# Recurrence burst split into five parts interleaved with the score tiles, with a PSUM bank held across them

A Trainium2 kernel in raw Bass, reviewed for correctness before it was run.

## The reference

~~~python
import numpy as np
import jax
import jax.numpy as jnp
def _softmax(x, axis=-1):
    return jax.nn.softmax(x, axis=axis)
def _gelu(x):
    return jax.nn.gelu(x, approximate=True)
def _silu(x):
    return jax.nn.silu(x)
def _sigmoid(x):
    return jax.nn.sigmoid(x)
def _layernorm(x, axis=-1, eps=1e-05):
    m = jnp.mean(x, axis=axis, keepdims=True)
    v = jnp.var(x, axis=axis, keepdims=True)
    return (x - m) / jnp.sqrt(v + eps)
def _scatter_add(tgt, idx, src, axis=0):
    return tgt.at[idx].add(src)
def _segment_sum(src, seg, n):
    return jax.ops.segment_sum(src, seg, n)
kernel_name = 'mk_seq_preln_d1_jaxref_r4_46ddff'
def setup_inputs(seed: int=0):
    np.random.seed(seed)
    _w = jnp.asarray
    def _L0_attn_setup():
        import jax, jax.numpy as jnp
        import numpy as np
        B, L, D, H = (1, 512, 256, 16)
        d = D // H
        def _forward(x, Wqkv_w, Wqkv_b, out_w, out_b, W_static, Lambda_raw, Gamma, gate_w1, gate_b1, gate_w2, gate_b2):
            Bb, Ll, Dm = x.shape
            Hh = Gamma.shape[0]
            dd = Dm // Hh
            scale = 1.0 / np.sqrt(dd)
            qkv = (x @ Wqkv_w + Wqkv_b).reshape(Bb, Ll, 3, Hh, dd)
            q = jnp.transpose(qkv[:, :, 0], (0, 2, 1, 3))
            k = jnp.transpose(qkv[:, :, 1], (0, 2, 1, 3))
            v = jnp.transpose(qkv[:, :, 2], (0, 2, 1, 3))
            scores = jnp.einsum('bhid,bhjd->bhij', q, k) * scale
            causal_mask = jnp.triu(jnp.full((Ll, Ll), -10000.0, dtype=scores.dtype), 1)
            attn = jax.nn.softmax(scores + causal_mask, axis=-1)
            y_softmax = jnp.einsum('bhij,bhjd->bhid', attn, v)
            retention = 1.0 - jax.nn.sigmoid(Lambda_raw)
            k_stp = k * scale
            def step(state, inp):
                q_t, k_t, v_t = inp
                hebbian = v_t[..., :, None] * k_t[..., None, :]
                state = retention * state + Gamma * hebbian
                y_t = jnp.einsum('bhij,bhj->bhi', W_static + state, q_t)
                return (state, y_t)
            state0 = jnp.zeros((Bb, Hh, dd, dd), x.dtype)
            qT = jnp.moveaxis(q, 2, 0)
            kT = jnp.moveaxis(k_stp, 2, 0)
            vT = jnp.moveaxis(v, 2, 0)
            _, ys = jax.lax.scan(step, state0, (qT, kT, vT))
            y_stp = jnp.moveaxis(ys, 0, 2)
            g = jax.nn.gelu(x @ gate_w1 + gate_b1, approximate=False)
            alpha = jax.nn.sigmoid(g @ gate_w2 + gate_b2)
            alpha = jnp.transpose(alpha, (0, 2, 1))[..., None]
            y = alpha * y_softmax + (1.0 - alpha) * y_stp
            y = jnp.transpose(y, (0, 2, 1, 3)).reshape(Bb, Ll, Dm)
            return y @ out_w + out_b
        key = jax.random.key(seed)
        ks = jax.random.split(key, 8)
        s = 1.0 / np.sqrt(D)
        return {'x': jax.random.normal(ks[0], (B, L, D), jnp.float32), 'Wqkv_w': jax.random.normal(ks[1], (D, 3 * D), jnp.float32) * s, 'Wqkv_b': jnp.zeros((3 * D,), jnp.float32), 'out_w': jax.random.normal(ks[2], (D, D), jnp.float32) * s, 'out_b': jnp.zeros((D,), jnp.float32), 'W_static': jnp.zeros((H, d, d), jnp.float32), 'Lambda_raw': jax.random.uniform(ks[3], (H, d, d), jnp.float32, -3.0, 3.0), 'Gamma': jax.random.uniform(ks[4], (H, d, d), jnp.float32, -0.5 / np.sqrt(d), 0.5 / np.sqrt(d)), 'gate_w1': jax.random.normal(ks[5], (D, D // 2), jnp.float32) * s, 'gate_b1': jnp.zeros((D // 2,), jnp.float32), 'gate_w2': jax.random.normal(ks[6], (D // 2, H), jnp.float32) * (1.0 / np.sqrt(D // 2)), 'gate_b2': jnp.zeros((H,), jnp.float32)}
    _L0_attn_in = _L0_attn_setup()
    def _L0_ffn_setup():
        import jax, jax.numpy as jnp
        import numpy as np
        FP8_MAX = 448.0
        def quant_fp8(x):
            amax = jnp.max(jnp.abs(x)).astype(jnp.float32)
            scale = jnp.minimum(FP8_MAX / jnp.maximum(amax, 1e-12), FP8_MAX)
            x_fp8 = jnp.clip(x * scale, -FP8_MAX, FP8_MAX).astype(jnp.float8_e4m3fn)
            return (x_fp8, 1.0 / scale)
        key = jax.random.key(seed)
        k1, k2, k3 = jax.random.split(key, 3)
        B, S, IN, OUT = (4, 2048, 256, 256)
        input = jax.random.normal(k1, (B, S, IN), dtype=jnp.float32)
        bound = 1.0 / np.sqrt(IN)
        weight = jax.random.uniform(k2, (OUT, IN), dtype=jnp.float32, minval=-bound, maxval=bound)
        bias = jax.random.uniform(k3, (OUT,), dtype=jnp.float32, minval=-bound, maxval=bound)
        return {'input': input, 'weight': weight, 'bias': bias}
    _L0_ffn_in = _L0_ffn_setup()
    _d = {'L0_attn_x': _L0_attn_in['x'], 'L0_attn_Wqkv_w': _L0_attn_in['Wqkv_w'], 'L0_attn_Wqkv_b': _L0_attn_in['Wqkv_b'], 'L0_attn_out_w': _L0_attn_in['out_w'], 'L0_attn_out_b': _L0_attn_in['out_b'], 'L0_attn_W_static': _L0_attn_in['W_static'], 'L0_attn_Lambda_raw': _L0_attn_in['Lambda_raw'], 'L0_attn_Gamma': _L0_attn_in['Gamma'], 'L0_attn_gate_w1': _L0_attn_in['gate_w1'], 'L0_attn_gate_b1': _L0_attn_in['gate_b1'], 'L0_attn_gate_w2': _L0_attn_in['gate_w2'], 'L0_attn_gate_b2': _L0_attn_in['gate_b2'], 'L0_ffn_weight': _L0_ffn_in['weight'], 'L0_ffn_bias': _L0_ffn_in['bias']}
    _x0 = _d['L0_attn_x']
    _d['L0_attn_x'] = jax.random.normal(jax.random.fold_in(jax.random.key(seed), 1), (1, 4096, 256), dtype=_x0.dtype)
    del _x0
    return _d
def reference(L0_attn_x, L0_attn_Wqkv_w, L0_attn_Wqkv_b, L0_attn_out_w, L0_attn_out_b, L0_attn_W_static, L0_attn_Lambda_raw, L0_attn_Gamma, L0_attn_gate_w1, L0_attn_gate_b1, L0_attn_gate_w2, L0_attn_gate_b2, L0_ffn_weight, L0_ffn_bias):
    def _L0_attn_ref(x, Wqkv_w, Wqkv_b, out_w, out_b, W_static, Lambda_raw, Gamma, gate_w1, gate_b1, gate_w2, gate_b2):
        import jax, jax.numpy as jnp
        import numpy as np
        B, L, D, H = (1, 512, 256, 16)
        d = D // H
        def _forward(x, Wqkv_w, Wqkv_b, out_w, out_b, W_static, Lambda_raw, Gamma, gate_w1, gate_b1, gate_w2, gate_b2):
            Bb, Ll, Dm = x.shape
            Hh = Gamma.shape[0]
            dd = Dm // Hh
            scale = 1.0 / np.sqrt(dd)
            qkv = (x @ Wqkv_w + Wqkv_b).reshape(Bb, Ll, 3, Hh, dd)
            q = jnp.transpose(qkv[:, :, 0], (0, 2, 1, 3))
            k = jnp.transpose(qkv[:, :, 1], (0, 2, 1, 3))
            v = jnp.transpose(qkv[:, :, 2], (0, 2, 1, 3))
            scores = jnp.einsum('bhid,bhjd->bhij', q, k) * scale
            causal_mask = jnp.triu(jnp.full((Ll, Ll), -10000.0, dtype=scores.dtype), 1)
            attn = jax.nn.softmax(scores + causal_mask, axis=-1)
            y_softmax = jnp.einsum('bhij,bhjd->bhid', attn, v)
            retention = 1.0 - jax.nn.sigmoid(Lambda_raw)
            k_stp = k * scale
            def step(state, inp):
                q_t, k_t, v_t = inp
                hebbian = v_t[..., :, None] * k_t[..., None, :]
                state = retention * state + Gamma * hebbian
                y_t = jnp.einsum('bhij,bhj->bhi', W_static + state, q_t)
                return (state, y_t)
            state0 = jnp.zeros((Bb, Hh, dd, dd), x.dtype)
            qT = jnp.moveaxis(q, 2, 0)
            kT = jnp.moveaxis(k_stp, 2, 0)
            vT = jnp.moveaxis(v, 2, 0)
            _, ys = jax.lax.scan(step, state0, (qT, kT, vT))
            y_stp = jnp.moveaxis(ys, 0, 2)
            g = jax.nn.gelu(x @ gate_w1 + gate_b1, approximate=False)
            alpha = jax.nn.sigmoid(g @ gate_w2 + gate_b2)
            alpha = jnp.transpose(alpha, (0, 2, 1))[..., None]
            y = alpha * y_softmax + (1.0 - alpha) * y_stp
            y = jnp.transpose(y, (0, 2, 1, 3)).reshape(Bb, Ll, Dm)
            return y @ out_w + out_b
        return _forward(x, Wqkv_w, Wqkv_b, out_w, out_b, W_static, Lambda_raw, Gamma, gate_w1, gate_b1, gate_w2, gate_b2)
    def _L0_ffn_ref(input, weight, bias):
        import jax, jax.numpy as jnp
        import numpy as np
        FP8_MAX = 448.0
        def quant_fp8(x):
            amax = jnp.max(jnp.abs(x)).astype(jnp.float32)
            scale = jnp.minimum(FP8_MAX / jnp.maximum(amax, 1e-12), FP8_MAX)
            x_fp8 = jnp.clip(x * scale, -FP8_MAX, FP8_MAX).astype(jnp.float8_e4m3fn)
            return (x_fp8, 1.0 / scale)
        prev_shape = input.shape
        x2d = input.reshape(-1, weight.shape[1])
        w_fp8, w_scale = quant_fp8(weight)
        x_fp8, x_scale = quant_fp8(x2d)
        acc = jnp.matmul(x_fp8.astype(jnp.float32), w_fp8.astype(jnp.float32).T)
        out2d = (acc * (x_scale * w_scale) + bias).astype(jnp.bfloat16)
        out = out2d.reshape(*prev_shape[:-1], weight.shape[0]).astype(input.dtype)
        return out
    x = L0_attn_x
    x = x + _L0_attn_ref(_layernorm(x, axis=-1), L0_attn_Wqkv_w, L0_attn_Wqkv_b, L0_attn_out_w, L0_attn_out_b, L0_attn_W_static, L0_attn_Lambda_raw, L0_attn_Gamma, L0_attn_gate_w1, L0_attn_gate_b1, L0_attn_gate_w2, L0_attn_gate_b2)
    x = x + _L0_ffn_ref(_layernorm(x, axis=-1), L0_ffn_weight, L0_ffn_bias)
    return x
_drawn_inputs = setup_inputs
def setup_inputs(seed=0):
    import zlib
    import numpy as np
    out = dict(_drawn_inputs(seed))
    spreads = {'L0_attn_Wqkv_b': (0.0, 0.1),
     'L0_attn_out_b': (0.0, 0.1),
     'L0_attn_W_static': (0.0, 0.1),
     'L0_attn_gate_b1': (0.0, 0.653),
     'L0_attn_gate_b2': (0.0, 0.567)}
    factors = {}
    for name, (base, spread) in spreads.items():
        noise = np.random.default_rng([zlib.crc32(name.encode()), seed]).standard_normal(out[name].shape)
        drawn = base * np.exp(spread * noise) if base else spread * noise
        out[name] = jnp.asarray(drawn.astype(out[name].dtype))
    for name, factor in factors.items():
        out[name] = (out[name] * factor).astype(out[name].dtype)
    return out
~~~

## The kernel before

This version passed the check below.

Parts that the change does not touch are left out, as marked.

~~~python
from contextlib import ExitStack
import concourse.bass as bass
from concourse import mybir
F32 = mybir.dt.float32
BF16 = mybir.dt.bfloat16
F16 = mybir.dt.float16
I32 = mybir.dt.int32
ALU = mybir.AluOpType
ACT = mybir.ActivationFunctionType
AX = mybir.AxisListType
P = 128
T, D, H = 4096, 256, 16
HD = D // H
CH = 512
NCH = T // CH
TPC = CH // P
NT = T // P
GH = 4
NG = H // GH
HALF = 2
HPH = H // HALF
GATE = D // 2
VW = 32
VN = HD + 1
SPLIT_Q = (0, 0, 1)
SPLIT_K = (0, 1, 0)
KS = len(SPLIT_Q) * HD
KR = KS + 2
SIDES = 2
SIDE = P // SIDES
PAIRS = GH // SIDES
GAIN = 64.0
SHIFT_UNIT = 2.0 ** 15
SCALE = HD ** -0.5
SCORE_SCALE = SCALE / GAIN ** 2
MASKED = -10000.0 / SCORE_SCALE
EPS = 1e-5
# ... lines 38 to 40 left out
EXPONENT_BITS = 0x7F800000
ORDER = (3, 4, 5, 6, 7, 2, 1, 0)
FIRST = 5
FIRST_USERS = 3
LONG_END = 1 + max(s for s in range(NCH) if ORDER[s] >= FIRST)
KEY_TILES = tuple(TPC * (c + 1) for c in ORDER)
TILE_AT = tuple(sum(KEY_TILES[:s]) for s in range(NCH))
TILES = sum(KEY_TILES)
MAXES = tuple(GH * TPC * (c + 1) for c in ORDER)
MAX_AT = tuple(sum(MAXES[:s]) for s in range(NCH))
N_MAX = sum(MAXES)
ITEMS = [(s, n) for s in range(NCH) for n in range(MAXES[s])]
AHEAD = MAXES[0] + MAXES[1]
SHIFT_LEAD = 1
OUT_LEAD = 2
STEP4 = 4
BLOCKS = CH // STEP4
LAGS = STEP4 - 1
LAG_SEGMENTS = ((0, 0), (1, 0), (2, 0), (1, 1), (2, 1), (2, 2))
LAG_PARTS = ((0, 1), (1, 3))
LAG_COLS = len(LAG_SEGMENTS) * BLOCKS
Q_PAD = CH + STEP4
UNITS = 64
SWEEP = 16
N_SWEEPS = UNITS // SWEEP
BATCH = 4
N_BATCHES = UNITS // BATCH
SWEEP_BATCHES = SWEEP // BATCH
PERIOD = TILES // N_BATCHES
LAST_PERIOD = 8
SCAN_AT, SCALE_AT, BURST_AT, KQ_AT, LAG_AT = 1, 1, 6, 2, 3
P_SLOTS = 3
S_BANKS = 3
M_BANKS = 4
O_BANK = S_BANKS + M_BANKS
TILE_ORDER = "SUMMSSMMSV"
RING = 2 * BATCH
PAIR = CH // 2
UNITS_PER_CHUNK = 7
STORES_PER_CHUNK = 16 * (3 + 2 + NG)
LOADS_PER_CHUNK = 16 * (1 + NG)
N_WEIGHTS = 13
PAD = 1024
STACK_LOADS = SIDES * len(SPLIT_K)
SHIFTED = 16 * 2 * SIDES
FIRST_USE = {0: "first", 2: "long", 3: "rest"}
LOADS = {
    "q3": ((3,), TILE_AT[1], 30 - TILES),
    "q4": ((4,), TILE_AT[2], 42 - TILES),
    "k_first": (range(FIRST), TILE_AT[FIRST_USERS], 64 - TILES),
    "v_first": (range(FIRST), TILE_AT[FIRST_USERS], 70 - TILES),
    "q5": ((5,), TILE_AT[3], 72 - TILES),
    "q6": ((6,), TILE_AT[4], 92 - TILES),
    "k_long": (range(FIRST, NCH), TILE_AT[LONG_END], 122 - TILES),
    "v_long": (range(FIRST, NCH), TILE_AT[LONG_END], 128 - TILES),
    "q7": ((7,), TILE_AT[LONG_END], 130 - TILES),
    "k_rest": (range(FIRST), TILES, 1),
    "v_rest": (range(FIRST), TILES, 7),
    "q2": ((2,), TILES, 20), "q1": ((1,), TILES, 26), "q0": ((0,), TILES, 32),
}
EARLY = [name for name in LOADS if LOADS[name][2] < 0]
LATER = [name for name in LOADS if LOADS[name][2] >= 0]
def transfers(name):
    return 1 if name[0] == "v" else STACK_LOADS
def max_item(s, n):
    c = ORDER[s]
    side, n = 1 - n % SIDES, n // SIDES
    pair, j, blk = n // (TPC * (c + 1)), n // (c + 1) % TPC, n % (c + 1)
    return pair, side, j, blk, CH if blk < c else (j + 1) * P
def recurrence_steps(last):
    period = LAST_PERIOD if last else PERIOD
    at = {}
    def add(t, *step):
        at.setdefault(t, []).append(step)
    for B in range(N_BATCHES):
        t = period * B
        for k in range(BATCH):
            if not (last and B + 2 >= N_BATCHES):
                add(t + k, "v_load", 0, BATCH * (B + 2) + k)
            if not (last and B + 1 >= N_BATCHES):
                add(t + SCALE_AT + k, "scale", 0, BATCH * (B + 1) + k)
        add(t + SCAN_AT, "scan", 0, B)
        add(t + BURST_AT, "burst", 0, B)
    for b in range(1, N_SWEEPS + (0 if last else 1)):
        add(period * (SWEEP_BATCHES * b - 4) + KQ_AT, "kq_load", 0, b)
        for part in range(len(LAG_PARTS)):
            add(period * (SWEEP_BATCHES * b - 2) + LAG_AT + part, "lag", 0, b, part)
    return at
def first_steps():
    loads = [("load", 0, name, n) for name in EARLY for n in range(transfers(name))]
    steps = [("load_units", 0, 0)] + [x for x in loads if x[2] not in (f"q{ORDER[0]}", "k_first")]
    release = None
    for s, n in ITEMS[:AHEAD]:
        steps.append(("max", 0, s, n))
        if release and n == 8:
            steps.append(release)
            for part in range(len(LAG_PARTS)):
                steps += [("lag", 0, 0, part, 2), ("lag_evac", 0, 0, part, 2)]
        if n == MAXES[s] - 1:
            steps += [("fold", 0, s), ("shift_turn", 0, s, s)]
            release = ("shift_split", 0, s, s)
    if release not in steps:
        steps.append(release)
    steps += [("scale", 0, n) for n in range(BATCH)]
    return steps
def group_steps(last):
    steps, turns, pending, evacuations = [], [], [], []
    todo = [(0,) + x for x in ITEMS[AHEAD:]] + ([] if last else [(1,) + x for x in ITEMS[:AHEAD]])
    used = 0
    recurrence = recurrence_steps(last)
    def next_bank():
        nonlocal used
        used += 1
        return (used - 1) % S_BANKS
    def maximum():
        d, s, n = todo.pop(0)
        steps.append(("max", d, s, n))
        if n == MAXES[s] - 1:
            steps.append(("fold", d, s))
            turns.append([SHIFT_LEAD, "shift_turn", "shift_split", d, s])
    def turn():
        if turns and turns[0][0] > 0:
            turns[0][0] -= 1
        elif turns:
            _, into, out_of, d, s = turns.pop(0)
            bank = next_bank()
            steps.extend([(into, d, s, bank), (out_of, d, s, bank)])
    def values():
        s, kt = pending.pop(0)
        steps.append(("values", 0, s, kt))
        if kt == KEY_TILES[s] - 1:
            steps.append(("out_evac", 0, s))
            turns.append([OUT_LEAD, "out_turn", "out_norm", 0, s])
    def recurrent(t, kinds):
        for step in recurrence.get(t, ()):
            if step[0] in kinds:
                steps.append(step)
    def contract(t):
        for step in recurrence.get(t, ()):
            if step[0] in ("burst", "lag"):
                bank = next_bank()
                steps.append(step + (bank,))
                evacuations.append((step[0] + "_evac",) + step[1:] + (bank,))
    for s in range(NCH):
        for kt in range(KEY_TILES[s]):
            t = TILE_AT[s] + kt
            for d, names in ((0, LATER), (1, [] if last else EARLY)):
                for name in names:
                    n = t - LOADS[name][2] - d * TILES
                    if 0 <= n < transfers(name):
                        steps.append(("load", d, name, n))
            h = 0
            for kind in TILE_ORDER:
                if kind == "S":
                    steps.append(("scores", 0, s, kt, h, next_bank()))
                    h += 1
                elif kind == "M" and todo:
                    maximum()
                elif kind == "V":
                    if pending:
                        values()
                    contract(t)
                elif kind == "U":
                    steps.extend(evacuations)
                    evacuations.clear()
                    recurrent(t, ("kq_load", "v_load", "scan", "scale"))
            turn()
            pending.append((s, kt))
    assert not todo and max(recurrence) < TILES
    values()
    steps.extend(evacuations)
    while turns:
        turns[0][0] = 0
        turn()
    return steps
def turn_numbers(steps):
    turns = [x[:3] for x in steps if x[0] in ("shift_turn", "out_turn")]
    return {x: n for n, x in enumerate(turns)}
def emptied_before(steps, tail):
    found, before = {}, dict(tail)
    counts = {"exp": 0, "turn": 0, "burst": 0, "lag": 0}
    for x in steps:
        if x[0] == "scores":
            kind, bank, fills, empties = "exp", x[5], True, True
        elif x[0] in ("shift_turn", "out_turn"):
            kind, bank, fills, empties = "turn", x[3], True, True
        elif x[0] in ("burst", "burst_evac"):
            kind, bank, fills, empties = "burst", x[3], x[0] == "burst", x[0] == "burst_evac"
        elif x[0] in ("lag", "lag_evac"):
            kind, bank, fills, empties = "lag", x[4], x[0] == "lag", x[0] == "lag_evac"
        else:
            continue
        if fills:
            found[x[:{"exp": 5, "lag": 4}.get(kind, 3)]] = before.get(bank)
        if empties:
            before[bank] = (kind, counts[kind])
            counts[kind] += 1
    return found, {bank: (kind, n - counts[kind]) for bank, (kind, n) in before.items()}
FIRST_STEPS, STEPS, LAST_STEPS = first_steps(), group_steps(False), group_steps(True)
FIRST_TURNS, STEP_TURNS, LAST_TURNS = turn_numbers(FIRST_STEPS), turn_numbers(STEPS), turn_numbers(LAST_STEPS)
FIRST_LAGS = len(LAG_PARTS)
STEP_LAGS = FIRST_LAGS * N_SWEEPS
STEP_TAIL = emptied_before(STEPS, {})[1]
FIRST_EMPTIED = emptied_before(FIRST_STEPS, {})[0]
STEP_EMPTIED = emptied_before(STEPS, STEP_TAIL)[0]
LAST_EMPTIED = emptied_before(LAST_STEPS, STEP_TAIL)[0]
def preln_attention_ffn_kernel(nc, x, wqkv, bqkv, out_w, out_b, w_static, lam, gamma, gate_w1,
                               gate_b1, gate_w2, gate_b2, ffn_wt, ffn_b, out):
    ctx = ExitStack()
    with ctx:
        def sb(name, shape, dt=F32, where=ctx):
            return where.enter_context(nc.sbuf_tensor(name, shape, dt))
        def sem(name):
            return ctx.enter_context(nc.semaphore(name))
        PS = ctx.enter_context(nc.psum_tensor("PS", [P, 8, CH], F32))
        qk_parts = nc.dram_tensor("qk_parts", [2, 2 * D, T], F16).ap()
        qkv_t = nc.dram_tensor("qkv_t", [3 * D, T], F32).ap()
        v_rows = nc.dram_tensor("v_rows", [NG, P, NT, GH * VN], F32).ap()
        y_soft = nc.dram_tensor("y_soft", [NG, T, GH * HD], F32).ap()
        y_stp_t = nc.dram_tensor("y_stp_t", [HALF, P, PAD + T], F32).ap()
        ident = sb("ident", [P, P])
# ... lines 262 to 267 left out
        same_head = sb("same_head", [P, HPH])
        decay = sb("decay", [P, STEP4, HALF * HD])
        gain = sb("gain", [P, STEP4, HALF * HD])
        static_j = sb("static_j", [P, HALF, P])
        carry = sb("carry", [P, HALF * HD])
# ... lines 273 to 351 left out
        with pro:
# ... lines 353 to 382 left out
            with nc.Block() as block:
                @block.sync
                def _(sp):
# ... lines 386 to 388 left out
                    def store(it, par):
# ... lines 390 to 394 left out
                        for n, made in enumerate([high_done, low_done]):
                            sp.wait_ge(made, it * 2 + par + 1)
                            sp.sem_inc(beats, 1)
                            sp.dma_start(qk_parts[n, :, rows].rearrange("(u p) t -> p u t", p=P),
                                         parts[:, par, n, :, :]).then_inc(stored[par], 16)
                        sp.wait_ge(vrow_evac, it * 4 + par * 2 + 4)
                        for g in range(NG):
# ... lines 402 to 408 left out
                    for half in range(2):
                        for to, of in ((ident_sides, ident_bf), (mask_qk_sides, mask_qk), (mask_kq_sides, mask_kq)):
                            for side in range(SIDES):
                                sp.dma_start(to[side * SIDE:(side + 1) * SIDE, half, :],
                                             of[half * SIDE:(half + 1) * SIDE, :]).then_inc(sides_made, 16)
                    with sp.Fori(0, NCH // 2 - 1) as it:
                        for par in range(2):
# ... lines 416 to 441 left out
                def _(pool):
# ... lines 443 to 476 left out
                    power(2)
                    pool.memset(sum_e[:, :, :, :, :], 0.0).then_inc(weights_made, 1)
                    pool.memset(decay_x[:, :, :].rearrange("p s (u x) -> p (s u) x", u=BATCH)[:, :, 0], 0.0)\
                        .then_inc(weights_made, 1)
# ... lines 481 to 487 left out
                    for c1 in range(3, NCH + 1):
                        power(c1)
                        if c1 - 3 < TPC:
# ... lines 491 to 495 left out
                            for d in range(LAGS):
                                pool.tensor_tensor(
                                    lag_sum[:, d].rearrange("p f (c k v) -> p (f c) k v", c=n_c, k=TPC)[:, :, k, :],
                                    heads, by_unit((d - 1) % STEP4, k), ALU.mult).then_inc(weights_made, 1)
                @block.tensor
                def _(pe):
# ... lines 502 to 517 left out
                    def project(it, par):
                        pe.wait_ge(xnt_evac, it * 4 + par * 2 + 4)
                        for u in range(UNITS_PER_CHUNK):
                            pe.wait_ge(proj_evac, it * 14 + par * 7 + (u + 5 if u < 3 else u + 4 if u > 3 else 4))
                            for c in range(HALF):
                                w = wqkv_sb[:, c, u * P:(u + 1) * P] if u < 6 else w1_sb[:, c, :]
# ... lines 524 to 526 left out
                    def turn_back(it, par):
                        pe.wait_ge(proj_evac, it * 14 + par * 7 + 13)
                        for half in range(HALF):
                            pe.wait_ge(vrow_evac, it * 4 + par * 2 + half + 2)
                            for j in range(TPC):
                                mm = pe.transpose(PS[:, 7, j * P:(j + 1) * P],
# ... lines 533 to 552 left out
                def _(act):
# ... lines 554 to 587 left out
                    def rows_and_logits(it, par):
                        for half in range(HALF):
                            act.wait_ge(vrow_ready, it * 4 + par * 2 + half + 1)
                            act.activation(vaug[:, par, :, half * HPH:(half + 1) * HPH, 0:HD],
                                           PS[:, 7, :].rearrange("p (j h d) -> p j h d", j=TPC, h=HPH),
# ... lines 593 to 615 left out
                def _(dve):
# ... lines 617 to 636 left out
                    def split(it, par):
                        c1 = it * 2 + par + 1
                        dve.wait_ge(proj_evac, it * 14 + par * 7 + 11)
                        dve.wait_ge(stored[par], it * STORES_PER_CHUNK + STORES_PER_CHUNK)
                        dve.tensor_copy(parts[:, par, 0], proj[:, par, 0:4]).then_inc(high_done, 1)
                        dve.wait_ge(high_done, c1)
                        dve.tensor_tensor(parts[:, par, 1], proj[:, par, 0:4], parts[:, par, 0], ALU.subtract)\
# ... lines 644 to 724 left out
        with att:
# ... lines 726 to 746 left out
            with nc.Block() as block:
                @block.sync
                def _(sp):
# ... lines 750 to 783 left out
                    def load_v_exp(g, n):
# ... lines 785 to 787 left out
                        sp.dma_start(v_exp[:, n % RING], v.rearrange("(h i) t -> h i t", i=HD)[:, i, :]
                                     .unsqueeze(1).broadcast_to([HPH, HD, CH])).then_inc(vexp_loaded[n % RING], 16)
                    def walk(group, steps, turns, turns_before, last):
                        for step in steps:
                            kind, g, s = step[0], group + step[1], step[2]
# ... lines 793 to 802 left out
                            elif kind == "kq_load":
                                sp.wait_ge(burst_done, g * N_BATCHES + SWEEP_BATCHES * s - SWEEP_BATCHES + 2)
                                sp.sem_inc(beats, 1)
                                sp.wait_ge(lag_weighted, g * (LAGS * N_SWEEPS) + LAGS * s + 1)
                                sp.sem_inc(beats, 1)
                                load_kq(g + s // N_SWEEPS, s % N_SWEEPS)
# ... lines 809 to 845 left out
                def _(pool):
                    def columns(B):
                        first = (B // SWEEP_BATCHES % HALF) * HD + B % SWEEP_BATCHES * BATCH
                        return slice(first, first + BATCH)
                    def by_lag(rows, lag):
                        steps = rows.rearrange("p (c e) -> p e c", e=STEP4)
                        return steps[:, 0:LAGS - lag], steps[:, lag:LAGS]
                    def lag_slots(tile, lag):
                        at = [n for n, (_, d) in enumerate(LAG_SEGMENTS) if d == lag]
                        return tile[:, at[0] * BLOCKS:(at[-1] + 1) * BLOCKS].rearrange("p (e c) -> p e c", c=BLOCKS)
                    def lag_products_of(g, b):
                        pool.wait_ge(kq_loaded[b % 2], g * 64 + 32 * (b // 2) + 32)
                        pool.wait_ge(lag_ready, g * STEP_LAGS + len(LAG_PARTS) * b + 1)
                        for lag in range(LAGS):
                            earlier, _ = by_lag(k_rows[:, b % 2], lag)
                            _, now = by_lag(q_rows[:, b % 2, 1:1 + CH], lag)
                            pool.tensor_tensor(lag_slots(kq, lag), earlier, now, ALU.mult).then_inc(lag_products, 1)
                    def lag_values(g, b):
                        n1 = g * N_SWEEPS + b + 1
                        pool.wait_ge(vch_loaded, n1 * 16)
                        pool.wait_ge(lag_emptied, g * STEP_LAGS + len(LAG_PARTS) * (b + 1) + STEP_LAGS)
                        for lag in range(LAGS):
                            earlier, _ = by_lag(v_chan, lag)
                            part = lag_slots(lags[:, b % 2], lag)
                            pool.tensor_tensor(part, part, earlier, ALU.mult).then_inc(lag_weighted, 1)
                        pool.wait_ge(lag_weighted, n1 * LAGS + 1)
                        total = lags[:, b % 2, BLOCKS:LAGS * BLOCKS]
                        pool.tensor_tensor(total, total, lags[:, b % 2, LAGS * BLOCKS:5 * BLOCKS], ALU.add)\
                            .then_inc(lag_summed, 1)
                        pool.wait_ge(lag_summed, n1 * 2 - 1)
                        total = lags[:, b % 2, 2 * BLOCKS:LAGS * BLOCKS]
                        pool.tensor_tensor(total, total, lags[:, b % 2, 5 * BLOCKS:LAG_COLS], ALU.add).then_inc(lag_summed, 1)
                    def products(g, B):
                        b = B // SWEEP_BATCHES
                        if B % SWEEP_BATCHES == 0:
                            pool.wait_ge(kq_loaded[b % 2], g * 64 + 32 * (b // 2) + 32)
                        for n in range(BATCH * B, BATCH * (B + 1)):
                            pool.wait_ge(vexp_loaded[n % RING], g * (16 * UNITS // RING) + 16 * (n // RING) + 16)
                            pool.tensor_tensor(v_exp[:, n % RING], v_exp[:, n % RING], k_rows[:, b % 2], ALU.mult)\
                                .then_inc(u_made, 1)
                    def block_sums(g, B):
                        n1 = g * N_BATCHES + B + 1
                        own = sums[:, B % 2]
                        for k in range(0, BATCH, 2):
                            slot = BATCH * (B % 2) + k
                            pool.wait_ge(u_scaled, g * UNITS + BATCH * B + k + 2)
                            pool.tensor_tensor(pairs[:, B % 2, k:k + 2], pairs[:, B % 2, k:k + 2],
                                               v_exp[:, slot:slot + 2, 1:CH:2], ALU.add).then_inc(pair_made, 1)
                        pool.wait_ge(carried, n1)
                        pool.sem_inc(beats, 1)
                        pool.tensor_copy(own[:, :, 0], carry[:, columns(B)]).then_inc(sums_made, 1)
                        pool.wait_ge(pair_made, n1 * 2)
                        pool.sem_inc(beats, 1)
# ... lines 899 to 904 left out
                    def weigh(g, B):
                        pool.wait_ge(scanned, g * N_BATCHES + B + 1)
                        pool.sem_inc(beats, 1)
                        pool.tensor_copy(carry[:, columns(B)], ends[:, B % 2, :, BLOCKS]).then_inc(carried, 1)
                        pool.wait_ge(burst_done, g * N_BATCHES + B + 1)
                        q = q_rows[:, B // SWEEP_BATCHES % 2].rearrange("p (c e) -> p c e", e=STEP4)
                        for k in range(BATCH):
                            pool.tensor_tensor(state[:, B % 2, k].rearrange("p (c e) -> p c e", e=STEP4),
                                               ends[:, B % 2, k].unsqueeze(2).broadcast_to([P, BLOCKS + 1, STEP4]), q,
                                               ALU.mult).then_inc(weighed, 1)
                    def group_batches(g, last):
                        for B in range(N_BATCHES):
# ... lines 917 to 940 left out
                def _(pe):
                    def max_scores(g, s, n):
# ... lines 943 to 958 left out
                        mm.then_inc(max_ready, 1)
                    def add_mask(bank, side, mask):
                        rows = slice(side * SIDE, (side + 1) * SIDE)
                        for half in range(2):
                            mm = pe.matmul(bank, ident_sides[rows, half, :], mask[rows, half, :], start=False, stop=(half == 1))
                        return mm
                    def wait_emptied(group, before, turns_before):
                        kind, n = before
                        lags_before = FIRST_LAGS if turns_before else 0
                        if kind == "exp":
                            pe.wait_ge(exp_done, group * GH * TILES + n + GH * TILES + 1)
                        elif kind == "turn":
                            pe.wait_ge(turn_emptied, group * len(STEP_TURNS) + turns_before + n + len(STEP_TURNS) + 1)
                        elif kind == "lag":
                            pe.wait_ge(lag_emptied, group * STEP_LAGS + lags_before + n + STEP_LAGS + 1)
                        else:
                            pe.wait_ge(burst_emptied, group * N_BATCHES + n + N_BATCHES + 1)
                    def scores(g, s, kt, h, bank):
                        c = ORDER[s]
                        pair, side = h // SIDES, h % SIDES
                        rows = slice(side * SIDE, side * SIDE + KR)
                        r = max(kt - TPC * c, 0)
                        if kt == 0 and h == 0:
                            pe.wait_ge(shift_loaded[s % 2], g * (SHIFTED * NCH // 2) + SHIFTED * (s // 2 + 2))
                        keys = K_first if s < FIRST_USERS and kt < FIRST * TPC else K_st
                        mm = pe.matmul(PS[:, bank, 0:CH - r * P], keys[rows, pair, kt * P:(kt + 1) * P],
                                       Q_st[rows, c, pair, r * P:CH], start=True, stop=(kt < TPC * c))
                        if kt >= TPC * c:
                            mm = add_mask(PS[:, bank, 0:P], side, mask_kq_sides)
                        mm.then_inc(scores_ready, 1)
                    def values(g, s, kt):
                        c = ORDER[s]
                        tile = TILE_AT[s] + kt
                        r = max(kt - TPC * c, 0)
                        if kt == 0:
                            pe.wait_ge(out_evacuated, g * NCH + s + 1)
                            if s in FIRST_USE:
                                pe.wait_ge(loaded["v_" + FIRST_USE[s]], g * 16 + 16)
                        v = V_first if s < FIRST_USERS and kt < FIRST * TPC else V_g
                        pe.wait_ge(exp_done, g * GH * TILES + GH * (tile + 1) + GH * TILES)
                        for h in range(GH):
                            mm = pe.matmul(PS[h * VW:h * VW + VN, O_BANK, r * P:CH], v[:, kt, h * VN:(h + 1) * VN],
                                           probs[:, tile % P_SLOTS, h, 0:CH - r * P],
                                           start=(kt == 0), stop=(kt == KEY_TILES[s] - 1))
                        mm.then_inc(values_done, 1)
                    def lag(g, b, part, bank):
                        pe.wait_ge(lag_products, g * (LAGS * N_SWEEPS) + LAGS * b + LAG_PARTS[part][1])
                        first = LAG_PARTS[part][0]
                        at = 0
                        for d in range(first, LAG_PARTS[part][1]):
                            cols = [n for n, x in enumerate(LAG_SEGMENTS) if x[1] == d]
                            width = len(cols) * BLOCKS
                            mm = pe.matmul(PS[:, bank, at:at + width], lag_sum[:, d, b % HALF, :],
                                           kq[:, cols[0] * BLOCKS:cols[0] * BLOCKS + width], start=True, stop=True)
                            at += width
                        mm.then_inc(lag_ready, 1)
                    def burst(g, B, bank):
                        b, q = B // SWEEP_BATCHES, B % SWEEP_BATCHES
                        half = b % HALF
                        def rows(e):
                            return PS[e * VW:(e + 1) * VW, bank, 0:BLOCKS]
                        if q == 0:
                            pe.wait_ge(lag_summed, g * (2 * N_SWEEPS) + 2 * b + 2)
                        pe.wait_ge(weighed, g * UNITS + BATCH * B + BATCH + 2 * BATCH)
                        now = q_rows[:, b % 2, 1:1 + CH].rearrange("p (c e) -> p e c", e=STEP4)
                        for e in range(STEP4):
                            pe.matmul(rows(e), static_j[:, half, q * VW:(q + 1) * VW], now[:, e], start=True, stop=False)
                        for e in range(LAGS):
                            pe.matmul(rows(e), ident[:, q * VW:(q + 1) * VW], lags[:, b % 2, e * BLOCKS:(e + 1) * BLOCKS],
                                      start=False, stop=False)
                        for k in range(BATCH):
                            own = state[:, B % 2, k]
                            for e in range(STEP4):
                                first = 1 + e if e < LAGS else 0
                                mm = pe.matmul(rows(e), sum_e[:, half, q * BATCH + k, e, :],
                                               own[:, 1 + e:1 + e + STEP4 * (BLOCKS - 1) + 1:STEP4],
                                               start=False, stop=(k == BATCH - 1))
                        mm.then_inc(burst_done, 1)
                    def walk(group, steps, emptied, turns_before):
                        for step in steps:
                            kind, g, s = step[0], group + step[1], step[2]
                            if kind == "max":
                                max_scores(g, s, step[3])
                            elif kind == "scores":
                                wait_emptied(group, emptied[step[:5]], turns_before)
                                scores(g, s, step[3], step[4], step[5])
                            elif kind == "values":
                                values(g, s, step[3])
                            elif kind == "burst":
                                wait_emptied(group, emptied[step[:3]], turns_before)
                                burst(g, s, step[3])
                            elif kind == "lag":
                                if emptied[step[:4]]:
                                    wait_emptied(group, emptied[step[:4]], turns_before)
                                lag(g, s, step[3], step[4])
                            elif kind == "shift_turn":
                                pe.wait_ge(folded, g * NCH + s + 1)
                                if emptied[step[:3]]:
                                    wait_emptied(group, emptied[step[:3]], turns_before)
                                pe.transpose(PS[0:GH * TPC, step[3], 0:P], neg_max[:, s % 2, :], ident[:, :])\
                                    .then_inc(shift_turned, 1)
                            elif kind == "out_turn":
                                pe.wait_ge(out_evacuated, g * NCH + s + 2)
                                wait_emptied(group, emptied[step[:3]], turns_before)
                                for j in range(TPC):
                                    mm = pe.transpose(PS[:, step[3], j * P:(j + 1) * P], o_t[:, s % 2, j * P:(j + 1) * P],
                                                      ident[:, :])
                                mm.then_inc(out_turned, 1)
                    walk(0, FIRST_STEPS, FIRST_EMPTIED, 0)
                    pe.wait_ge(ones_ready, 6)
                    pe.wait_ge(turn_emptied, len(STEP_TURNS) + len(FIRST_TURNS))
                    pe.wait_ge(lag_emptied, STEP_LAGS + FIRST_LAGS)
                    with pe.Fori(0, NG - 1) as group:
                        walk(group, STEPS, STEP_EMPTIED, len(FIRST_TURNS))
                    walk(NG - 1, LAST_STEPS, LAST_EMPTIED, len(FIRST_TURNS))
                @block.scalar
                def _(act):
                    def walk(g, steps):
                        for step in steps:
                            kind, s = step[0], step[2]
                            if kind == "scores":
                                tile, h = TILE_AT[s] + step[3], step[4]
                                r = max(step[3] - TPC * ORDER[s], 0)
                                if h == 0:
# ... lines 1083 to 1087 left out
                            elif kind == "scale":
                                col = (s // SWEEP % HALF) * HD + s % SWEEP
                                B = s // BATCH
                                act.wait_ge(u_made, g * UNITS + s + 1)
                                if s % BATCH == 0 and steps is not FIRST_STEPS:
                                    act.wait_ge(sums_made, g * (2 * N_BATCHES) + 2 * B)
                                act.activation(pairs[:, B % 2, s % BATCH, :], v_exp[:, s % RING, 0:CH:2], ACT.Identity,
                                               scale=decay[:, 0, col:col + 1]).then_inc(u_scaled, 1)
                            elif kind == "lag_evac":
                                part = step[3]
                                width = LAG_COLS // len(LAG_PARTS)
                                act.wait_ge(lag_ready, g * STEP_LAGS + len(LAG_PARTS) * s + part + 2)
                                if part == 0 and steps is not FIRST_STEPS:
                                    act.wait_ge(burst_done, g * N_BATCHES + SWEEP_BATCHES * (s - 1) + 2)
                                act.activation(lags[:, s % 2, part * width:(part + 1) * width], PS[:, step[4], 0:width],
                                               ACT.Identity).then_inc(lag_emptied, 1)
# ... lines 1104 to 1107 left out
                            elif kind == "burst_evac":
                                act.wait_ge(burst_done, g * N_BATCHES + s + 3)
                                act.wait_ge(stp_stored[s % 2], g * (16 * N_BATCHES // 2) + 16 * (s // 2) + 16)
                                act.activation(stp_sb[:, s % 2], PS[:, step[3], 0:BLOCKS], ACT.Identity).then_inc(burst_emptied, 1)
                    walk(0, FIRST_STEPS)
                    with act.Fori(0, NG - 1) as group:
# ... lines 1114 to 1116 left out
                def _(dve):
                    def walk(group, steps):
                        for step in steps:
                            kind, g, s = step[0], group + step[1], step[2]
                            if kind == "max":
# ... lines 1122 to 1128 left out
                                dve.tensor_reduce(pmax[:, s % 2, pair * TPC + j:GH * TPC:PAIRS * TPC, blk],
                                                  PS[:, bank:bank + SIDES, 0:width], AX.X, ALU.max).then_inc(max_done, 1)
                            elif kind == "fold":
                                dve.wait_ge(max_done, g * (N_MAX // SIDES) + (MAX_AT[s] + MAXES[s] + M_BANKS) // SIDES)
# ... lines 1133 to 1154 left out
                            elif kind == "scan":
                                dve.wait_ge(sums_made, g * (2 * N_BATCHES) + 2 * s + 4)
                                dve.wait_ge(weighed, g * UNITS + BATCH * s + BATCH)
                                dve.wait_ge(carried, g * N_BATCHES + s - 1 + HALF * HD // BATCH)
                                dve.tensor_tensor_scan(ends[:, s % 2].rearrange("p u x -> p (u x)"),
# ... lines 1160 to 1169 left out
        with fin:
# ... lines 1171 to 1215 left out
            with nc.Block() as block:
# ... lines 1217 to 1345 left out
                def _(dve):
                    def by_head(rows):
                        return rows.rearrange("p j (h i) -> p j h i", h=HPH)
                    def recurrence(par, half):
                        return PS[:, 2 * par + half, :].rearrange("p (j i h) -> p j h i", j=TPC, i=HD)
                    def difference(it, par):
# ... lines 1352 to 1438 left out
def kernel(L0_attn_x, L0_attn_Wqkv_w, L0_attn_Wqkv_b, L0_attn_out_w, L0_attn_out_b, L0_attn_W_static,
# ... lines 1440 to 1464 left out
    args = {n: nc.dram_tensor(n, a.shape, F32, kind="ExternalInput").ap() for n, a in inputs.items()}
    out = nc.dram_tensor("out", [T, D], F32, kind="ExternalOutput").ap()
# ... lines 1467 to 1470 left out
~~~

## The change

The recurrence's burst was one block of 23 matmuls at the end of a tile, during which TensorE fed no scores to ScalarE. The change cuts it into five parts: the static and lag terms first, then one part per unit. The parts are issued at three new "R" places per tile, so score and max matmuls run between them. The burst's bank is kept out of the three-bank rotation while its parts are pending, and each unit's part waits only for its own weighed state.

~~~diff
--- before.py
+++ after.py
@@ -72,9 +72,10 @@
 P_SLOTS = 3
 S_BANKS = 3
 M_BANKS = 4
 O_BANK = S_BANKS + M_BANKS
-TILE_ORDER = "SUMMSSMMSV"
+TILE_ORDER = "SUMMRSSRMMRSV"
+BURST_PARTS = 1 + BATCH
 RING = 2 * BATCH
 PAIR = CH // 2
 UNITS_PER_CHUNK = 7
 STORES_PER_CHUNK = 16 * (3 + 2 + NG)
@@ -146,12 +147,15 @@
 def group_steps(last):
     steps, turns, pending, evacuations = [], [], [], []
     todo = [(0,) + x for x in ITEMS[AHEAD:]] + ([] if last else [(1,) + x for x in ITEMS[:AHEAD]])
     used = 0
+    held, parts = [], []
     recurrence = recurrence_steps(last)
     def next_bank():
         nonlocal used
         used += 1
+        while (used - 1) % S_BANKS in held:
+            used += 1
         return (used - 1) % S_BANKS
     def maximum():
         d, s, n = todo.pop(0)
         steps.append(("max", d, s, n))
@@ -176,12 +180,22 @@
             if step[0] in kinds:
                 steps.append(step)
     def contract(t):
         for step in recurrence.get(t, ()):
-            if step[0] in ("burst", "lag"):
+            if step[0] == "lag":
                 bank = next_bank()
                 steps.append(step + (bank,))
                 evacuations.append((step[0] + "_evac",) + step[1:] + (bank,))
+            elif step[0] == "burst":
+                held.append(next_bank())
+                parts.extend([step + (held[0], part) for part in range(BURST_PARTS)])
+    def burst_part():
+        if parts:
+            step = parts.pop(0)
+            steps.append(step)
+            if not parts:
+                evacuations.append(("burst_evac",) + step[1:4])
+                held.clear()
     for s in range(NCH):
         for kt in range(KEY_TILES[s]):
             t = TILE_AT[s] + kt
             for d, names in ((0, LATER), (1, [] if last else EARLY)):
@@ -199,8 +213,10 @@
                 elif kind == "V":
                     if pending:
                         values()
                     contract(t)
+                elif kind == "R":
+                    burst_part()
                 elif kind == "U":
                     steps.extend(evacuations)
                     evacuations.clear()
                     recurrent(t, ("kq_load", "v_load", "scan", "scale"))
@@ -224,9 +240,9 @@
             kind, bank, fills, empties = "exp", x[5], True, True
         elif x[0] in ("shift_turn", "out_turn"):
             kind, bank, fills, empties = "turn", x[3], True, True
         elif x[0] in ("burst", "burst_evac"):
-            kind, bank, fills, empties = "burst", x[3], x[0] == "burst", x[0] == "burst_evac"
+            kind, bank, fills, empties = "burst", x[3], x[0] == "burst" and x[4] == 0, x[0] == "burst_evac"
         elif x[0] in ("lag", "lag_evac"):
             kind, bank, fills, empties = "lag", x[4], x[0] == "lag", x[0] == "lag_evac"
         else:
             continue
@@ -1011,30 +1027,32 @@
                             mm = pe.matmul(PS[:, bank, at:at + width], lag_sum[:, d, b % HALF, :],
                                            kq[:, cols[0] * BLOCKS:cols[0] * BLOCKS + width], start=True, stop=True)
                             at += width
                         mm.then_inc(lag_ready, 1)
-                    def burst(g, B, bank):
+                    def burst(g, B, bank, part):
                         b, q = B // SWEEP_BATCHES, B % SWEEP_BATCHES
                         half = b % HALF
                         def rows(e):
                             return PS[e * VW:(e + 1) * VW, bank, 0:BLOCKS]
+                        if part > 0:
+                            k = part - 1
+                            pe.wait_ge(weighed, g * UNITS + BATCH * B + k + 1 + 2 * BATCH)
+                            own = state[:, B % 2, k]
+                            for e in range(STEP4):
+                                mm = pe.matmul(rows(e), sum_e[:, half, q * BATCH + k, e, :],
+                                               own[:, 1 + e:1 + e + STEP4 * (BLOCKS - 1) + 1:STEP4],
+                                               start=False, stop=(k == BATCH - 1))
+                            if k == BATCH - 1:
+                                mm.then_inc(burst_done, 1)
+                            return
                         if q == 0:
                             pe.wait_ge(lag_summed, g * (2 * N_SWEEPS) + 2 * b + 2)
-                        pe.wait_ge(weighed, g * UNITS + BATCH * B + BATCH + 2 * BATCH)
                         now = q_rows[:, b % 2, 1:1 + CH].rearrange("p (c e) -> p e c", e=STEP4)
                         for e in range(STEP4):
                             pe.matmul(rows(e), static_j[:, half, q * VW:(q + 1) * VW], now[:, e], start=True, stop=False)
                         for e in range(LAGS):
                             pe.matmul(rows(e), ident[:, q * VW:(q + 1) * VW], lags[:, b % 2, e * BLOCKS:(e + 1) * BLOCKS],
                                       start=False, stop=False)
-                        for k in range(BATCH):
-                            own = state[:, B % 2, k]
-                            for e in range(STEP4):
-                                first = 1 + e if e < LAGS else 0
-                                mm = pe.matmul(rows(e), sum_e[:, half, q * BATCH + k, e, :],
-                                               own[:, 1 + e:1 + e + STEP4 * (BLOCKS - 1) + 1:STEP4],
-                                               start=False, stop=(k == BATCH - 1))
-                        mm.then_inc(burst_done, 1)
                     def walk(group, steps, emptied, turns_before):
                         for step in steps:
                             kind, g, s = step[0], group + step[1], step[2]
                             if kind == "max":
@@ -1044,10 +1062,11 @@
                                 scores(g, s, step[3], step[4], step[5])
                             elif kind == "values":
                                 values(g, s, step[3])
                             elif kind == "burst":
-                                wait_emptied(group, emptied[step[:3]], turns_before)
-                                burst(g, s, step[3])
+                                if step[4] == 0:
+                                    wait_emptied(group, emptied[step[:3]], turns_before)
+                                burst(g, s, step[3], step[4])
                             elif kind == "lag":
                                 if emptied[step[:4]]:
                                     wait_emptied(group, emptied[step[:4]], turns_before)
                                 lag(g, s, step[3], step[4])
~~~

## The check

The check is the build for the chip, then a run in the instruction-level simulator with its race detector on. The run must end, and the outputs must be finite and agree with the reference within bounds. The ways it can end:

A. it passes
B. a data race: two accesses to the same memory (SBUF, PSUM or DRAM) that nothing orders, a PSUM bank conflict among them
C. a semaphore race: a wait that different increments can meet, or an increment or clear that is not ordered with a wait and can change what the wait sees
D. deadlock or hang: instructions wait on each other for ever, whether the build finds the cycle, the simulator stops, or the run times out
E. NaN or inf turns up in an output or on the way
F. wrong values: finite, but they differ from the reference by more than the check allows
G. a read of memory that was never written or still holds another tile's data, or an access out of bounds
H. the build refuses the kernel: no space, an operand or instruction that the hardware rules do not allow, or a check of the builder such as low-precision accumulation
I. the chip stops the program with an error

## The review, before the run

**Riskiest: the burst's PSUM bank between its last part and its evacuation.** TensorE fills bank h and ScalarE empties it at `burst_evac`. `held` should keep every other user out until then. However, `burst_part` runs `held.clear()` when the last part is appended, while the evacuation is only queued and is emitted at the next "U".

Take a burst contracted at "V" of tile t.
- In `"SUMMRSSRMMRSV"`, parts 0 to 2 go to tile t+1. Parts 3 and 4 go to the first two R places of t+2.
- `burst_evac` follows the first S of t+3.
- Without turns, `next_bank` is called 4 + 3 = 7 times while h is held. It yields h+1, h+2, h+1, h+2, h+1, h+2, h+1.
- After the clear, the last S of t+2 gets h+2 and the first S of t+3 gets h, ahead of U.
- One turn in the held window shifts the parity, and the last S of t+2 gets h instead.
- In the old order at most a turn and one S came between the fill and U, so three banks sufficed.

`emptied_before` does not repair this. A burst fill leaves `before[h]` at the older emptier, so the intruder's wait is already met. Burst 0 (t = 6) is overwritten by the scores of tile 9. ScalarE then evacuates raw scores as recurrence output, which is finite but wrong. That case is ordered: scores, `scores_ready`, exp, then the evacuation on the same engine.

**When the intruder is a turn.** PERIOD is 144 // 16 = 9, so bursts are contracted at 9B+6.
- Output turns come two tiles after TILE_AT[s+1]: 18, 38, 62, 90, 122, 134, 142.
- Shift turns come at 24, 52, 84, 96, 104, 108, 124.
- Burst 6 has t = 60, and the turn at 62 falls at the end of t+2 with no earlier turn in the window. `out_turn` therefore takes h. Burst 14 (t = 132, turn 134) repeats this.
- Tile 63 issues S into h+1, then `burst_evac` on h, then S into h+2 and S into h.
- For that last S, `before[h]` went from ("turn", n) to ("burst", 6), so TensorE waits on `burst_emptied` and not on `turn_emptied`.

The reader of the turned tile, `out_norm`, sits in left-out lines. `turn_emptied` is one ordered count for both kinds of turn, and ScalarE has only four hidden lines there, so VectorE is the likely reader. Its read of h is then unordered against TensorE's new scores.

The max path does not close the gap. The first max pair of tile 63 waits for a reduction from tile 62 that precedes `out_norm` in VectorE's order. `out_norm` and `burst_evac` are also two engines on one bank with no order between them. The Trainium skill's page "PSUM — Partial Sum Buffer" lists two engines on the same bank and quadrant, reads included, as a collision.

**Checked and found safe.**
- `weighed`: part k waits for 64g + 4B + k + 1 + 8. The last part's value equals the old wait.
- `burst_done`: still one increment per burst, on part 4, so `state`, `lags` and `q_rows` are released only after their last read.
- Part 0 keeps the `lag_summed` wait. Only its first matmuls set `start=True`, and unit 3 closes each group with `stop`.
- Lag banks: lags are contracted at 3 and 4 modulo the period and bursts at 6, so no lag falls in a held window.
- Deadlock: burst waits move later in TensorE's order. `weigh` B needs bursts only through B-2, and `kq_load` needs bursts already issued.
- Tail: burst 15 is contracted at tile 141 and its parts end in tile 143. Its evacuation is emitted after the loop.
- Max banks 3 to 6 and the output bank 7 are untouched. Key slices `[:3]` and `[1:4]` fit the longer tuples.

The place deserving least trust is `held.clear()` in `burst_part`. The bank should stay held until the evacuation is emitted. Overwritten bursts make the values wrong in any case, but the unordered VectorE read at burst 6 should be reported during the run, before outputs are compared.

A 3%, B 54%, C 2%, D 2%, E 1%, F 36%, G 1%, H 1%, I 0%.

Forecast: B.

## The result

The version failed with a data race.

~~~text
PsumBankConflict: PSUM bank conflict (core 0): Activation READ(PS) and the earlier DVE READ(PS) both use PSUM bank 0, partitions 0-31, and nothing orders them: the earlier instruction is DVE instruction #382 and engine Activation is only synchronized with DVE instructions through #378. Two engines may not access one 2048-byte PSUM bank within the same 32-partition quadrant at the same time, reads included and whether or not their bytes overlap (here partitions 0-127 on DVE and 0-127 on Activation): the bank is one single-ported RAM per partition and the hardware does not arbitrate. On trn2 the NEFF runs to completion and NRT reports TRAINIUM_NC_ERROR_TYPE_PSUM_COLLISION (NRT_EXEC_COMPLETED_WITH_ERR, code 1004), a colliding read can return corrupted data and a colliding Activation or DVE write is mostly dropped; measured for every pairing of a PE write, an Activation read or write and a DVE read or write in one block, clean across quadrants and across banks. Order the two with a semaphore wait, or put them on different banks. (neuron-cc's scheduler fences such pairs, in a pass concourse does not run; Tile serializes the accesses to each PSUM bank.)
Prior Instruction I-19692 : DVE TensorTensor wait:S[denom_ready]>=R[DVE_tmp_19240] out=[dt.float32@y_sb_set:[[512, 128], [1, 256]]] in=[dt.float32@PS_set:[[4096, 128], [32, 16], [1, 16]], dt.float32@rden_set:[[32, 128], [1, 16], [0, 16]]] op=AluOpType.mult  update:S[turn_emptied]++1
Current Instruction I-15580 : ACT Activation wait:S[stp_stored0]>=R[Activation_tmp_15577] out=[dt.float32@stp_sb_set:[[256, 128], [1, 128]]] in=[dt.float32@PS_set:[[4096, 128], [1, 128]], 0, 1, 0] func=ActivationFunctionType.Identity  update:S[burst_emptied]++1
~~~

## The repair

A later version passed the same check. Against the failing version:

~~~diff
--- before.py
+++ after.py
@@ -188,19 +188,18 @@
             elif step[0] == "burst":
                 held.append(next_bank())
                 parts.extend([step + (held[0], part) for part in range(BURST_PARTS)])
     def burst_part():
         if parts:
             step = parts.pop(0)
             steps.append(step)
             if not parts:
                 evacuations.append(("burst_evac",) + step[1:4])
-                held.clear()
     for s in range(NCH):
         for kt in range(KEY_TILES[s]):
             t = TILE_AT[s] + kt
             for d, names in ((0, LATER), (1, [] if last else EARLY)):
                 for name in names:
                     n = t - LOADS[name][2] - d * TILES
                     if 0 <= n < transfers(name):
                         steps.append(("load", d, name, n))
             h = 0
@@ -212,18 +211,20 @@
                     maximum()
                 elif kind == "V":
                     if pending:
                         values()
                     contract(t)
                 elif kind == "R":
                     burst_part()
                 elif kind == "U":
                     steps.extend(evacuations)
+                    if "burst_evac" in [x[0] for x in evacuations]:
+                        held.clear()
                     evacuations.clear()
                     recurrent(t, ("kq_load", "v_load", "scan", "scale"))
             turn()
             pending.append((s, kt))
     assert not todo and max(recurrence) < TILES
     values()
     steps.extend(evacuations)
     while turns:
         turns[0][0] = 0
~~~

## Which parts matter

Each of these was run through the same check:

- only the part of the repair at lines 221 to 221 (from `evacuations.clear()`) of the failing version: failed with a data race, as before

## Why

**Cause.** In `burst_part`, the last part runs two things together:

`evacuations.append(("burst_evac",) + step[1:4])`
`held.clear()`

The bank goes back to `next_bank` while its evacuation is still only queued. `burst_evac` enters the step list at the next "U", after the first S of the following tile.

**How the message arises.** The loop's bursts are contracted at tile 9B+6, so burst 6 falls at tile 60. The earlier calls count as follows:
- 61 tiles of four scores: 244;
- six earlier bursts, each one call and three skips of its held bank: 24;
- turns at tiles 18, 24, 38 and 52: 4;
- lags at tiles 21, 22, 57 and 58: 4.

The sum is 276, and 276 % 3 = 0, so burst 6 holds bank 0.

Parts 0 to 2 go into tile 61. Parts 3 and 4 go to the first two R places of tile 62, where bank 0 is released. With h = 0, the seven scores inside the window take banks 1, 2, 1, 2, 1, 2, 1. The last S of tile 62 takes bank 2. The output turn due at the end of tile 62 then gets bank 0.

TensorE may write there. `emptied_before` leaves `before[0]` at an older emptier until `burst_evac`, so that wait is already met. VectorE then reads bank 0 in `out_norm`. In tile 63 ScalarE reads it in `burst_evac`, which waits on `burst_done` and `stp_stored` and on nothing that VectorE signals after `out_norm`.

The message agrees:
- the VectorE instruction multiplies by `rden` into `y_sb` and increments `turn_emptied`;
- the Activation waits on `stp_stored0`, an even burst, and increments `burst_emptied`;
- the bank is 0. Burst 14, which meets the turn at tile 134, would hold 608 % 3 = 2;
- both waits compare with registers, which fits `STEPS` in the Fori rather than the last group.

**The repair.** It has two edits, and both matter.
- Removing `held.clear()` from `burst_part` keeps the bank out of the rotation after the last part.
- The new clear follows `steps.extend(evacuations)`. From then on `before[h]` is `("burst", B)`, and the next filler waits on `burst_emptied`.

In the example the turn at tile 62 gets bank 1 and the first S of tile 63 gets bank 2. Bank 0 is not given out again until `burst_evac` is in the list.

The run of parts decides for the removal: adding the new clear alone still raced, because the old clear had already released the bank. The removal alone was not run. By the code, `held` would then only grow. `held[0]` would name the first burst's bank for every later one, and `next_bank` would find no free bank.

The test for `"burst_evac"` is also needed by reading. "U" comes in every tile, so an unconditional clear would free the bank at tile t+1.

This cures the fault and does not merely silence the checker: the bank keeps the burst's result until it is read, and the repaired version passed, outputs included.

**Not settled.** The message does not name the loop trip. The bodies of `out_norm` and `shift_split` are left out. The failing run stopped at the conflict, so the wrong values that the overwritten bank implies were not observed.

## On a chip

Yes. The Trainium skill's page "PSUM — Partial Sum Buffer" gives `PSUM_COLLISION` and status 1004 for a ScalarE read and a VectorE read that overlap on one bank and quadrant, with wrong data returned. By the code there is harm even without an overlap in time: `burst_evac` reads scores or a turned output in place of the recurrence, so the results would be wrong (not run).

## The review in hindsight

The review was right in letter and place. The deciding step was following bank h past the last part: "`held.clear()` when the last part is appended, while the evacuation is only queued". It then looked for a case where the intruder is read by another engine, and found the turn at tile 62, between burst 6's last part and its evacuation. It did not work out h; counting `used` gives bank 0, which the message confirms.

It led with VectorE's read against TensorE's next scores. The pair reported first was the one it named second, "`out_norm` and `burst_evac` are also two engines on one bank with no order between them".

One real flaw is the tail line under "Checked and found safe". For burst 15 the turn at tile 142 makes eight calls in the window, so the last S of tile 143 takes h before the evacuation after the loop. That bank is overwritten like the others. The review's own rule about one turn in the window would have shown it.

## What to carry to other kernels

When one PSUM fill is spread over several scheduled steps, keep its bank out of the rotation until the step that empties it is emitted, not merely queued, and make the next filler wait for that step. From where the rotation stands at the last fill, trace the allocator calls up to the emptying, including occasional ones such as turns, and see whether one returns that bank; comparing their number with the number of free banks is not enough, since here two calls with two other banks already reached it. If the emptied-by bookkeeping changes only at the evacuation, it cannot protect a bank handed out earlier. Two reads by different engines of one bank and quadrant need ordering too.
